# A change to a kernel

A Trainium2 kernel in raw Bass. Each change is traced through the code before it is run; then its result is given, and at the end why.

## The inputs

The reference program's inputs, by name, type and shape:

~~~text
x: float32 [16, 256, 256]
ctx_1024: float32 [16, 77, 256]
mask_BxS2_ik1: int32 [16, 77]
mask_Bx1xSxS2_ik1: int32 [16, 1, 256, 77]
g_xattn: float32 [4]
g_ffn: float32 [4]
L0_xattn_Wq: float32 [256, 256]
L0_xattn_bq: float32 [256]
L0_xattn_Wk: float32 [256, 256]
L0_xattn_bk: float32 [256]
L0_xattn_Wv: float32 [256, 256]
L0_xattn_bv: float32 [256]
L0_xattn_Wo: float32 [256, 256]
L0_xattn_bo: float32 [256]
L0_ffn_wq: float32 [256, 256]
L0_ffn_wk: float32 [256, 256]
L0_ffn_wv: float32 [256, 256]
L0_ffn_wo: float32 [256, 256]
L0_ffn_w_router: float32 [256, 8]
L0_ffn_wg: float32 [8, 256, 704]
L0_ffn_wu: float32 [8, 256, 704]
L0_ffn_wd: float32 [8, 704, 256]
L0_ffn_g1: float32 [256]
L0_ffn_g2: float32 [256]
L1_xattn_Wq: float32 [256, 1024]
L1_xattn_Wk: float32 [256, 1024]
L1_xattn_Wv: float32 [256, 1024]
L1_xattn_Wo: float32 [1024, 256]
L1_xattn_bo: float32 [256]
L1_ffn_weight_q: int8 [256, 256]
L1_ffn_weight_scale: float32 [256]
L1_ffn_bias: float32 [256]
L2_xattn_wq: float32 [256, 256]
L2_xattn_wk: float32 [256, 256]
L2_xattn_wv: float32 [256, 256]
L2_xattn_wo: float32 [256, 256]
L2_xattn_bq: float32 [256]
L2_xattn_bk: float32 [256]
L2_xattn_bv: float32 [256]
L2_xattn_bo: float32 [256]
L2_ffn_Wg: float32 [8, 256]
L2_ffn_W1: float32 [8, 512, 256]
L2_ffn_W2: float32 [8, 256, 512]
L2_ffn_W3: float32 [8, 512, 256]
L3_xattn_ln_g: float32 [256]
L3_xattn_ln_b: float32 [256]
L3_xattn_cln_g: float32 [256]
L3_xattn_cln_b: float32 [256]
L3_xattn_Wq: float32 [256, 1024]
L3_xattn_Wkv: float32 [256, 128]
L3_xattn_Wo: float32 [1024, 256]
L3_xattn_Wff1: float32 [256, 2048]
L3_xattn_Wff2: float32 [1024, 256]
L3_ffn_CB: float32 [256, 256]
L3_ffn_SCB: float32 [256]
L3_ffn_bias: float32 [256]
~~~

## The kernel

This version passes the check below. Parts that the changes do not touch are left out, as marked.

~~~python
from contextlib import ExitStack, contextmanager
import numpy as np
import concourse.bass as bass
from concourse import mybir
F32 = mybir.dt.float32
F16 = mybir.dt.float16
I32 = mybir.dt.int32
U32 = mybir.dt.uint32
ALU = mybir.AluOpType
ACT = mybir.ActivationFunctionType
AX = mybir.AxisListType
P = 128
BATCH, SEQ, DIM = 16, 256, 256
KEYS = 77
TOKENS = BATCH * SEQ
TILES = TOKENS // P
DC = DIM // P
HEADS = 16
# ... lines 19 to 41 left out
    def count(self, per, plus):
        if self.i is None:
            return per * self.off + plus
        assert per * (2 + self.off) + plus > 0, (per, self.off, plus)
        return self.i * (2 * per) + (per * self.off + plus)
def wait(eng, sem, value):
    if isinstance(value, int) and value <= 0:
        return
    eng.wait_ge(sem, value)
# ... lines 51 to 59 left out
def over_steps(eng, nu, fns, n=BATCH):
    def body(b):
        for j in range(nu):
            for fn in fns:
                for db in (-1, 0, 1, 2):
                    if (b + db).valid():
                        fn(b + db, j - db * nu)
    for b in (-2, -1, 0, 1):
        body(At(None, b, n))
    with eng.Fori(1, n // 2 - 1) as i:
        body(At(i, 0, n))
        body(At(i, 1, n))
    for b in (n - 2, n - 1, n):
        body(At(None, b, n))
# ... lines 74 to 82 left out
    c.ct = [sb(f"ctx_T_{p}", [P, DC, BATCH * KEYS], F16) for p in ("hi", "lo")]
# ... lines 84 to 103 left out
    c.bank = [ctx.enter_context(nc.psum_tensor(f"bank{i}", [P, 512], F32)) for i in range(8)]
    return c
def prepare(nc, c, names):
    with ExitStack() as ctx:
        cx = ctx.enter_context(nc.sbuf_tensor("ctx_rows", [KEYS, BATCH, DIM], F32))
        graw = ctx.enter_context(nc.sbuf_tensor("gates_raw", [P, 8], F32))
        sem = ctx.enter_context(stage_semaphores(nc, "prepare"))
        loaded_x, loaded_ctx, loaded_g = sem("loaded_x"), sem("loaded_ctx"), sem("loaded_g")
        const, selected = sem("const"), sem("selected")
        full, hi_done, free = sem("full"), sem("hi_done"), sem("free")
# ... lines 114 to 137 left out
        def _(pe):
            pe.wait_ge(selected, 2)
            pe.wait_ge(loaded_ctx, 16)
            for g in range(groups):
                d, b0 = g % DC, g // DC * 4
                wait(pe, free, g - 1)
# ... lines 144 to 159 left out
        def _(dve):
            for g in range(groups):
# ... lines 162 to 164 left out
                nc.vector.tensor_tensor(c.ct[1][:, d, cols], c.bank[g % 2][:, 0:4 * KEYS],
                                        c.ct[0][:, d, cols], ALU.subtract).then_inc(free, 1)
# ... lines 167 to 174 left out
def prep_weights(nc, c, pool, w):
# ... lines 176 to 185 left out
    if w.rows is not None:
        n = w.rows.shape[1]
        raw, lo = c.row_raw, c.row_lo
        pool.dma_start(raw[0:1, 0:n], w.rows).then_inc(w.row_dma, 16)
# ... lines 190 to 195 left out
        nc.gpsimd.tensor_copy(c.rows[w.slot][0:1, 0:n], raw[0:1, 0:n]).then_inc(w.row_step, 1)
        pool.wait_ge(w.row_step, m + 1)
        nc.gpsimd.tensor_tensor(lo[0:1, 0:n], raw[0:1, 0:n], c.rows[w.slot][0:1, 0:n],
                                ALU.subtract).then_inc(w.row_step, 1)
        pool.wait_ge(w.row_step, m + 2)
        pool.dma_start(c.rows[w.slot][1:2, 0:n], lo[0:1, 0:n]).then_inc(w.row_dma, 16)
        pool.wait_ge(w.row_dma, 32)
def split_chunk(nc, c, pool, w, k, chunks):
    o, n = chunks[k]
    src, scaled = c.w_stage[:, k % 2, 0:n], c.w_scaled[:, 0:n]
    hi, lo = (c.arena[w.slot][:, i, o:o + n] for i in range(2))
    factor = c.w_scale[:, 0:1].broadcast_to([P, n])
    pool.wait_ge(w.landed[k % 2], 16 * (k // 2 + 1))
    nc.gpsimd.tensor_tensor(hi, src, factor, ALU.mult).then_inc(w.step, 1)
    nc.gpsimd.tensor_tensor(scaled, src, factor, ALU.mult).then_inc(w.step, 1)
    pool.wait_ge(w.step, 3 * k + 2)
    nc.gpsimd.tensor_tensor(lo, scaled, hi, ALU.subtract).then_inc(w.step, 1)
# ... lines 213 to 219 left out
        sem = lambda n: ctx.enter_context(nc.semaphore(f"{tag}_{n}"))
# ... lines 221 to 234 left out
        for par in range(2):
            store(i * 2 + par, par)
            load(i * 2 + (par + 2), par)
    for par in range(2):
        store(e.chunks - 2 + par, par)
    for par in range(2):
        sp.wait_ge(e.stored[par], 16 * (e.chunks // 2))
def split_experts(nc, c, pool, e):
    factor = c.w_scale[:, 0:1].broadcast_to([P, STAGED])
    def chunk(k, par, pair, first):
        src, scaled, hi, lo = c.w_stage[:, par, :], c.w_scaled[:], c.e_split[:, par, 0, :], c.e_split[:, par, 1, :]
# ... lines 246 to 248 left out
        nc.gpsimd.tensor_tensor(hi, src, factor, ALU.mult).then_inc(e.step, 1)
        nc.gpsimd.tensor_tensor(scaled, src, factor, ALU.mult).then_inc(e.step, 1)
        pool.wait_ge(e.step, k * 3 + 2)
        nc.gpsimd.tensor_tensor(lo, scaled, hi, ALU.subtract).then_inc(e.step, 1)
        pool.wait_ge(e.step, k * 3 + 3)
    for par in range(2):
        chunk(par, par, 0, True)
    with pool.Fori(1, e.chunks // 2) as i:
        for par in range(2):
# ... lines 258 to 260 left out
        sem = ctx.enter_context(stage_semaphores(nc, tag))
# ... lines 262 to 291 left out
def three_products(nc, out, stationary, moving, first=True, last=True):
    (ah, al), (bh, bl) = stationary, moving
    nc.tensor.matmul(out, ah, bh, start=first, stop=False)
    nc.tensor.matmul(out, ah, bl, start=False, stop=False)
    return nc.tensor.matmul(out, al, bh, start=False, stop=last)
class Attention:
    def __init__(self, tag, kind, weights, gate=None, shared_kv=False, add_mask=None, clip_mask=None,
# ... lines 299 to 302 left out
        self.dh = 64 if kind == "cross64" else 16
        self.causal = kind == "self16"
        self.kw = P if self.causal else KEYS
        self.key_tiles = SEQ // P if self.causal else 1
        self.scale = self.dh ** -0.5 / (W_SCALE * W_SCALE)
# ... lines 308 to 319 stand in the diff
                self.fronts = [("xT", -8), ("q0", -7), ("q1", -6.5), ("q2", -6), ("q3", -5), ("k0", -4),
                               ("k1", -3), ("v0", -2.5), ("v1", -2)]
# ... lines 322 to 327 stand in the diff
        for t in range(2):
            last = max(i for i, u in enumerate(self.units) if u[0] == t)
            self.outs += [("turn", t, k, last + 4 + k) for k in range(parts)]
            self.outs += [("project", t, 0, last + 4 + parts)]
        self.no = len(self.outs)
def attention(nc, c, a, next_weights, experts=None):
    dh, kw, nu, nf, no, units = a.dh, a.kw, a.nu, a.nf, a.no, a.units
    nkt = a.key_tiles
    wide = a.kind == "cross64"
    v_heads = 1 if a.shared_kv else HEADS
    with ExitStack() as ctx:
        def sb(name, shape, dt):
            return ctx.enter_context(nc.sbuf_tensor(f"{a.tag}_{name}", shape, dt))
        sem = ctx.enter_context(stage_semaphores(nc, a.tag))
        xn = sb("xn", [P, 2, DIM], F32)
        xt = [sb(f"xT_{p}", [P, DC, SEQ], F16) for p in ("hi", "lo")]
        q_parts = ("hi", "lo") if wide else ("stack",)
        k_chunks = 1 if a.shared_kv else HEADS // 2
        qt = [[sb(f"qT_{p}{i}", [P, HEADS // 2, SEQ], F16) for p in q_parts] for i in range(2)]
        kt = [[sb(f"kT_{p}{i}", [P, k_chunks, kw * nkt], F16) for p in q_parts] for i in range(2)]
        v = [[sb(f"v_{p}{i}", [P, nkt, v_heads, dh + 1], F16) for p in ("hi", "lo")] for i in range(2)]
        e = [sb(f"exp{i}", [P, 512], F32) for i in range(2)]
        pt = [[sb(f"pT_{p}{i}", [P, 512], F16) for p in ("hi", "lo")] for i in range(2)]
# ... lines 351 to 354 left out
        ot = [sb(f"oT_{p}", [P, a.o_chunks, P], F16) for p in ("hi", "lo")]
# ... lines 356 to 359 left out
        if not wide:
            qs = sb("q_stack", [P, 2, HEADS, 4, 16], F16)
            ks = sb("k_stack", [P, nkt, HEADS, 4, 16], F16)
        if a.add_mask is not None:
            mask_i = sb("mask_i", [KEYS, BATCH], I32)
            mask_f = sb("mask_f", [KEYS, BATCH], F32)
            mask_h = sb("mask_h", [KEYS, BATCH], F16)
# ... lines 367 to 371 left out
        if a.causal:
            cos_t = sb("cos", [P, 2, 16], F32)
            sin_t = sb("sin", [P, 2, 16], F32)
            raw = [sb(f"raw{i}", [P, 2, HEADS, 16], F32) for i in range(2)]
            rot = [sb(f"rot{i}", [P, 2, HEADS, 16], F32) for i in range(2)]
            half = sb("rot_half", [P, 2, HEADS, 16], F32)
            future = sb("future", [P, P], F16)
# ... lines 379 to 385 stand in the diff
        t_full, p_hi, p_lo = sem("pT_full"), sem("hi"), sem("lo")
        pv_full, rden_done, norm_done = sem("pv_full"), sem("rden_done"), sem("norm_done")
        o_full, o_hi, o_free = sem("o_full"), sem("o_hi"), sem("o_free")
# ... lines 389 to 395 left out
        if wide and a.shared_kv:
            k_off, v_off, o_off, kn, vn = 2048, 2048 + 256, 2048 + 256 + 128, P, 64
        elif wide:
            k_off, v_off, o_off, kn, vn = 2048, 4096, 6144, 1024, 1024
# ... lines 400 to 407 stand in the diff
        turns = [x for x in a.outs if x[0] == "turn"]
        def blocks(u):
            t, h0, nh, kts = units[u]
            return [(i * len(kts) + j, h0 + 2 * i, k) for i in range(nh) for j, k in enumerate(kts)]
        def turned_w(m):
            return (m + 7) // 8 * 8
# ... lines 414 to 416 left out
        a.tables = 2 if a.causal else 0
        a.loads = a.tables + (1 if a.add_mask is not None else 0) + (2 if a.affine else 0)
        @block.gpsimd
        def _(pool):
# ... lines 421 to 424 left out
            if a.causal:
# ... lines 426 to 431 left out
            if not wide:
                const(nc.gpsimd.memset(qs[:, :, :, 3, :], 0.0))
                const(nc.gpsimd.memset(ks[:, :, :, 3, :], 0.0))
                if a.add_mask is not None:
                    const(nc.gpsimd.memset(qs[:, :, :, 3, 0:1], W_SCALE * W_SCALE))
            for i in range(2):
                const(nc.gpsimd.memset(v[i][0][:, :, :, dh:dh + 1], 1.0))
                const(nc.gpsimd.memset(v[i][1][:, :, :, dh:dh + 1], 0.0))
            if a.add_mask is not None:
                pool.wait_ge(loaded, 16 * a.loads)
                factor = -CLIP / (a.scale * W_SCALE * W_SCALE)
# ... lines 443 to 453 stand in the diff
                    nc.gpsimd.tensor_tensor(half[:, :, :, 0:8], raw[i][:, :, :, 8:16], table(sin_t, slice(0, 8)),
                                            ALU.mult).then_inc(rot_step, 1)
                    nc.gpsimd.tensor_tensor(half[:, :, :, 8:16], raw[i][:, :, :, 0:8], table(sin_t, slice(8, 16)),
                                            ALU.mult).then_inc(rot_step, 1)
# ... lines 458 to 464 stand in the diff
                        nc.gpsimd.tensor_tensor(st[:, :, :, blk, :], rot[i][:], st[:, :, :, 0, :],
                                                ALU.subtract).then_inc(stack_lo, 1)
            if a.causal:
                pool.wait_ge(loaded, 16 * a.loads)
                over_steps(pool, nu, (rotate,))
# ... lines 470 to 473 left out
        def _(sp):
            n = 0
            def load(dst, src):
                nonlocal n
                n += 1
                sp.dma_start(dst, src).then_inc(loaded, 16)
            if a.add_mask is not None:
                load(mask_i[:], a.add_mask)
            if a.causal:
# ... lines 483 to 491 left out
            if a.clip_mask is not None:
                def masks(b, s):
                    if s != -nu - 1:
# ... lines 495 to 498 left out
                over_steps(sp, nu, (masks,))
        @block.tensor
        def _(pe):
            if a.causal:
                pe.wait_ge(const_ready, 4)
            def scores(b, s):
                u = s + 1
                if not 0 <= u < nu:
                    return
# ... lines 508 to 514 stand in the diff
                    qp = [head_rows(x, h, q_cols) for x in qt[b.off % 2]]
                    kp = [head_rows(x, h, k_cols, a.shared_kv) for x in kt[b.off % 2]]
                    if wide:
                        last = three_products(nc, out, qp, kp)
                    else:
                        diagonal = a.causal and k == t
# ... lines 521 to 524 left out
            def turn_probs(b, s):
                u = s - 1
                if not 0 <= u < nu:
                    return
                wait(pe, exp_done, b.count(nu, u + 1))
                wait(pe, p_lo, b.count(nu, u - 1))
# ... lines 531 to 534 left out
            def times_v(b, s):
                u = s - 2
                if not 0 <= u < nu:
                    return
# ... lines 539 to 552 stand in the diff
                for n, (what, t, k, at) in enumerate(a.outs):
                    if at != s:
                        continue
                    wait(pe, o_free, b.count(no, n))
                    if what == "turn":
                        last_unit = max(i for i, u in enumerate(units) if u[0] == t)
                        wait(pe, norm_done, b.count(nu, last_unit + 1))
                        m = min(4, a.o_chunks)
                        for j in range(m):
                            ch = 4 * k + j
                            last = nc.tensor.transpose(o_bank[:, j * P:(j + 1) * P],
                                                       o[t][:, ch * P:(ch + 1) * P], c.ident[:])
                    else:
                        for ch in range(a.o_chunks):
                            last = three_products(nc, o_bank[:, 0:DIM], [x[:, ch, :] for x in ot],
                                                  weight(o_off + ch * DIM, DIM), first=ch == 0,
                                                  last=ch == a.o_chunks - 1 and not a.biased)
                        if a.biased:
                            last = nc.tensor.matmul(o_bank[:, 0:DIM], c.ones_rows[:], rows[:, 3 * DIM:4 * DIM],
                                                    start=False, stop=True)
                    last.then_inc(o_full, 1)
            def project_rows(out, lhs, off, n, width, bias=None, m=P):
                for d in range(DC):
                    last = three_products(nc, out, [x[d] for x in lhs], weight(off + d * width, n),
# ... lines 577 to 579 left out
                                            start=False, stop=True)
                return last
            def front(b, s, half=0):
# ... lines 583 to 589 stand in the diff
                        wait(pe, xn_ready, b.count(1, 1))
                        for d in range(DC):
                            for t in range(2):
                                col = (d * 2 + t) * P
                                last = nc.tensor.transpose(f_bank[:, col:col + P], xn[:, t, d * P:(d + 1) * P],
                                                           c.ident[:])
                    elif what == "q" or (a.causal and what in "kv"):
                        i = "qkv".index(what)
                        for t in range(2):
                            last = project_rows(f_bank[:, t * 256:t * 256 + 256], x_tile[t], i * 512, 256, 256,
                                                bias=i if a.biased else None)
                    elif what == "kv" and not wide:
                        kk = keys()
                        for i in (1, 2):
                            last = project_rows(f_bank[0:KEYS, (i - 1) * 256:i * 256], kk, i * 512, 256, 256,
                                                bias=i if a.biased else None, m=KEYS)
                    elif what == "kv":
                        kk = keys()
                        for d in range(DC):
                            last = three_products(nc, f_bank[:, 0:KEYS], weight(k_off + d * kn, P),
                                                  [x[d] for x in kk], first=d == 0, last=d == DC - 1)
                        last = project_rows(f_bank[0:KEYS, 128:128 + 64], kk, v_off, 64, 64)
# ... lines 612 to 639 left out
                    last.then_inc(f_full, 1)
            def early_front(b, s):
# ... lines 642 to 644 left out
        def _(act):
            if a.affine:
                act.wait_ge(loaded, 16 * a.loads)
            def probs_hi(b, s):
# ... lines 649 to 651 left out
                wait(act, t_full, b.count(nu, u + 1))
                wait(act, pv_full, b.count(nu, u - 1))
                nc.scalar.copy(pt[u % 2][0][0:kw, :], c.bank[2 + u % 2][0:kw, :]).then_inc(p_hi, 1)
            def exps(b, s):
                if not 0 <= s < nu:
                    return
                t, h0, nh, kts = units[s]
                wait(act, shift_done, b.count(nu, s + 1))
                wait(act, t_full, b.count(nu, s - 1))
# ... lines 661 to 666 left out
            def output(b, s):
                for n, (what, t, k, at) in enumerate(a.outs):
                    if at == s and what == "turn":
                        act.wait_ge(o_full, b.count(no, n + 1))
                        m = min(4, a.o_chunks)
                        nc.scalar.copy(ot[0][:, 4 * k:4 * k + m, :].rearrange("p c n -> p (c n)"),
                                       o_bank[:, 0:m * P]).then_inc(o_hi, 1)
# ... lines 674 to 682 stand in the diff
                                last = nc.scalar.activation(xf[:, d, :], f_bank[:, d * SEQ:(d + 1) * SEQ], ACT.Identity,
                                                            bias=norm_b[:, d:d + 1], scale=norm_g[:, d:d + 1])
                        else:
                            last = nc.scalar.copy(xt[0][:].rearrange("p d n -> p (d n)"), f_bank[:])
# ... lines 687 to 693 stand in the diff
                    elif what == "q":
                        for blk in (0, 2):
                            last = nc.scalar.copy(qs[:, :, :, blk, :],
                                                  f_bank[:].rearrange("p (t h d) -> p t h d", t=2, h=HEADS))
                        last.then_inc(f_hi, 1)
                    elif what == "kv" and not wide:
                        kf = f_bank[0:KEYS, 0:256].rearrange("p (h d) -> p h d", h=HEADS)
                        vf = f_bank[0:KEYS, 256:512].rearrange("p (h d) -> p h d", h=HEADS)
                        nc.scalar.copy(ks[0:KEYS, 0, :, 0, :], kf)
                        nc.scalar.copy(ks[0:KEYS, 0, :, 1, :], kf)
                        nc.scalar.copy(v[par][0][0:KEYS, 0, :, 0:dh], vf).then_inc(f_hi, 1)
                    elif what == "kv":
# ... lines 706 to 717 stand in the diff
                    elif what[0] == "k":
                        ch = 4 * int(what[1])
                        nc.scalar.copy(kt[par][0][:, ch:ch + 4, :].rearrange("p c n -> p (c n)"),
                                       f_bank[:, 0:4 * KEYS]).then_inc(f_hi, 1)
                    else:
                        h = 8 * int(what[1])
# ... lines 724 to 730 stand in the diff
                            for blk in blks:
                                last = nc.scalar.copy(st[:, :, :, blk, :], rot[i][:])
# ... lines 733 to 739 stand in the diff
            def maxima(b, s):
                u = s + 1
                if not 0 <= u < nu:
# ... lines 743 to 746 left out
                wait(dve, s_full, b.count(nu, u + 1))
                if a.clip_mask is not None:
                    if u == 0:
                        wait(dve, cm_ready, b.count(1, 1))
                    wait(dve, exp_done, b.count(nu, u - 1))
                    dst = clipped[:, u % 2, :].rearrange("p (h k) -> p h k", h=nh)
                    bound = CLIP / a.scale
                    upper = cm_u[:, b.off % 2, t, :].unsqueeze(1).broadcast_to([P, nh, KEYS])
                    nc.vector.scalar_tensor_tensor(out=dst, in0=src, scalar=-bound, in1=upper,
                                                   op0=ALU.max, op1=ALU.min).then_inc(clip_done, 1)
                    dve.wait_ge(clip_done, b.count(nu, u + 1))
                    src = dst
                nc.vector.tensor_reduce(top[:, u % 2, 0:nh], src, AX.X, ALU.max).then_inc(top_done, 1)
            def reciprocals(b, s):
                u = s - 3
# ... lines 762 to 768 stand in the diff
                u = s + 1
                if not 0 <= u < nu:
                    return
                nh = units[u][2]
                dve.wait_ge(top_done, b.count(nu, u + 1))
                nc.vector.tensor_scalar(shift[:, u % 2, 0:nh], top[:, u % 2, 0:nh], -a.scale, None,
                                        ALU.mult).then_inc(shift_done, 1)
            def normalise(b, s):
                u = s - 3
# ... lines 778 to 784 stand in the diff
                                        ALU.mult).then_inc(norm_done, 1)
            def probs_lo(b, s):
                u = s - 1
                if not 0 <= u < nu:
                    return
                dve.wait_ge(p_hi, b.count(nu, u + 1))
                nc.vector.tensor_tensor(pt[u % 2][1][0:kw, :], c.bank[2 + u % 2][0:kw, :], pt[u % 2][0][0:kw, :],
                                        ALU.subtract).then_inc(p_lo, 1)
            def output(b, s):
                for n, (what, t, k, at) in enumerate(a.outs):
                    if at != s:
                        continue
                    if what == "turn":
                        i = [x for x in turns].index((what, t, k, at))
                        m = min(4, a.o_chunks)
                        dve.wait_ge(o_hi, b.count(len(turns), i + 1))
                        nc.vector.tensor_tensor(ot[1][:, 4 * k:4 * k + m, :].rearrange("p c n -> p (c n)"),
                                                o_bank[:, 0:m * P],
                                                ot[0][:, 4 * k:4 * k + m, :].rearrange("p c n -> p (c n)"),
                                                ALU.subtract).then_inc(o_free, 1)
# ... lines 805 to 807 left out
                    if a.store == "x":
                        nc.vector.scalar_tensor_tensor(out=c.x[:, tile, :], in0=o_bank[:, 0:DIM],
                                                       scalar=c.gates_w[:, a.gate:a.gate + 1], in1=c.x[:, tile, :],
                                                       op0=ALU.mult, op1=ALU.add).then_inc(o_free, 1)
                    elif a.store == "h+":
                        nc.vector.scalar_tensor_tensor(out=c.h[:, tile, :], in0=o_bank[:, 0:DIM],
                                                       scalar=1.0 / W_SCALE ** 2, in1=c.h[:, tile, :],
                                                       op0=ALU.mult, op1=ALU.add).then_inc(o_free, 1)
                    else:
                        nc.vector.tensor_scalar(c.h[:, tile, :], o_bank[:, 0:DIM], 1.0 / W_SCALE ** 2, None,
                                                ALU.mult).then_inc(o_free, 1)
            def front(b, s, half=0):
                par = b.off % 2
                if s == -nu - 1 and not half:
                    for t in range(2):
                        tile = b.count(2, t)
                        args = (c.mv[:, tile, 0:1], c.rstd[:, bass.ds(tile, 1)])
                        last = nc.vector.tensor_scalar(xn[:, t, :], c.x[:, tile, :], *args, ALU.subtract, ALU.mult)
                        if t == 1:
                            last.then_inc(xn_ready, 1)
                        if a.store == "h+":
                            r1 = c.rstd1[:, bass.ds(tile, 1)]
# ... lines 830 to 843 stand in the diff
                        flat = xf[:].rearrange("p d n -> p (d n)")
# ... lines 845 to 862 stand in the diff
                        nc.vector.tensor_tensor(ks[0:KEYS, 0, :, 2, :], kf, ks[0:KEYS, 0, :, 0, :], ALU.subtract)
                        if a.add_mask is not None:
# ... lines 865 to 888 stand in the diff
                i = b.off % 2
                dve.wait_ge(cm_landed[i], b.count(8, 16 - 8 * i))
                nc.vector.tensor_scalar(cm_t[:, i], cm_i[:, i], 0, NEG_BIG, ALU.is_equal, ALU.mult).then_inc(cm_step, 1)
                dve.wait_ge(cm_step, b.count(1, 1))
# ... lines 893 to 899 stand in the diff
        sb = lambda n, sh, dt: ctx.enter_context(nc.sbuf_tensor(f"{tag}_{n}", sh, dt))
        sem = ctx.enter_context(stage_semaphores(nc, tag))
        w8 = sb("w_int8", [P, DC, DIM // 4], I32)
        w = sb("w_f16", [P, DC, DIM], F16)
# ... lines 904 to 907 left out
        xq = [sb(f"xq{i}", [P, 2, DIM], F16) for i in range(2)]
        xqt = [sb(f"xqT{i}", [P, DC, SEQ], F16) for i in range(2)]
# ... lines 910 to 924 left out
        def _(dve):
            def quantise(b, s):
# ... lines 927 to 949 left out
                nc.vector.tensor_scalar(xq[i][:], qb[:], ROUND, None, ALU.subtract).then_inc(step, 1)
# ... lines 951 to 999 left out
        def _(act):
            def copy(b, s):
                if s != -1:
                    return
                i = b.off % 2
                act.wait_ge(turned, b.count(1, 1))
                wait(act, product, b.count(1, -1))
                nc.scalar.copy(xqt[i][:].rearrange("p d n -> p (d n)"),
                               c.bank[i][:].bitcast(F16)[:, 0:2 * SEQ]).then_inc(copied, 1)
            over_steps(act, 1, (copy,))
def scaled_linear(nc, c, tag, gate, weights):
    with ExitStack() as ctx:
        sb = lambda n, sh, dt: ctx.enter_context(nc.sbuf_tensor(f"{tag}_{n}", sh, dt))
        sem = ctx.enter_context(stage_semaphores(nc, tag))
        s_row, b_row = sb("scale_row", [P, DIM], F32), sb("bias_row", [P, DIM], F32)
        xn = [sb(f"xn{i}", [P, 2, DIM], F32) for i in range(2)]
        xt = [[sb(f"xT_{p}{i}", [P, DC, SEQ], F16) for p in ("hi", "lo")] for i in range(2)]
# ... lines 1017 to 1028 left out
        def _(dve):
# ... lines 1030 to 1038 left out
            def split(b, s):
# ... lines 1040 to 1042 left out
                hi, lo = (x[:].rearrange("p d n -> p (d n)") for x in xt[i])
                dve.wait_ge(hi_done, b.count(1, 1))
                nc.vector.tensor_tensor(lo, c.bank[i][:], hi, ALU.subtract).then_inc(lo_done, 1)
# ... lines 1046 to 1064 left out
        def _(act):
            def copy(b, s):
                if s != -1:
                    return
                i = b.off % 2
                act.wait_ge(turned, b.count(1, 1))
                nc.scalar.copy(xt[i][0][:].rearrange("p d n -> p (d n)"), c.bank[i][:]).then_inc(hi_done, 1)
# ... lines 1072 to 1098 left out
def norm_context(nc, c, tag, gain, shift):
    with ExitStack() as ctx:
        sb = lambda n, sh, dt: ctx.enter_context(nc.sbuf_tensor(f"{tag}_{n}", sh, dt))
        sem = ctx.enter_context(stage_semaphores(nc, tag))
# ... lines 1103 to 1119 left out
        def _(dve):
# ... lines 1121 to 1127 left out
            for k in range(BATCH):
                nc.vector.tensor_scalar(cx[:, k, :], cx[:, k, :], mv[:, k, 0:1], rstd[:, k:k + 1],
                                        ALU.subtract, ALU.mult).then_inc(normed, 1)
            for grp in range(groups):
# ... lines 1132 to 1136 left out
                nc.vector.tensor_tensor(c.ct[1][:, d, cols], scaled[:, grp % 2, :], c.ct[0][:, d, cols],
                                        ALU.subtract).then_inc(lo_done, 1)
# ... lines 1139 to 1167 left out
        self.tag, self.weights, self.nh, self.gate = tag, weights, hidden, gate
        self.norm_g, self.norm_b, self.experts, self.steps, self.dynamic = norm_g, norm_b, experts, steps, dynamic
def gated_ff(nc, c, f, next_weights=None, r=None):
    nh, n_steps, routed = f.nh, f.steps, f.experts is not None
    with ExitStack() as ctx:
        sb = lambda n, sh, dt: ctx.enter_context(nc.sbuf_tensor(f"{f.tag}_{n}", sh, dt))
        sem = ctx.enter_context(stage_semaphores(nc, f.tag))
        xn = [sb(f"rows{i}", [P, 2, DIM], F32) for i in range(2)]
        xt = [[sb(f"xT_{p}{i}", [P, DC, SEQ], F16) for p in ("hi", "lo")] for i in range(2)]
        silu = [sb(f"silu{i}", [P, SEQ], F32) for i in range(2)]
        prod = [sb(f"prod{i}", [P, SEQ], F32) for i in range(2)]
        g = [[sb(f"g_{p}{i}", [P, nh, SEQ], F16) for p in ("hi", "lo")] for i in range(2)]
# ... lines 1180 to 1321 left out
        def _(act):
# ... lines 1323 to 1330 left out
            def hi(b, s):
# ... lines 1332 to 1337 left out
                nc.scalar.copy(g[b.off % 2][0][:, j, :], prod[j % 2][:]).then_inc(g_hi, 1)
# ... lines 1339 to 1352 left out
        def _(dve):
# ... lines 1354 to 1360 left out
            def lo(b, s):
# ... lines 1362 to 1366 left out
                nc.vector.tensor_tensor(lo_part, prod[j % 2][:], hi_part, ALU.subtract).then_inc(g_lo, 1)
# ... lines 1368 to 1382 left out
            def rows_lo(b, s):
# ... lines 1384 to 1392 left out
                nc.vector.tensor_tensor(lo_part, src, hi_part, ALU.subtract).then_inc(x_free, 1)
            def update(b, s):
                if s != nh + 3:
                    return
                dve.wait_ge(down_full, b.count(1, 1))
                bank = c.bank[4 + b.off % 2]
                two = bass.ds(b.count(2, 0), 2)
                if not routed:
                    nc.vector.scalar_tensor_tensor(out=y[b.off % 2][:], in0=bank[:].rearrange("p (t d) -> p t d", t=2),
                                                   scalar=1.0 / W_SCALE, in1=c.h[:, two, :],
                                                   op0=ALU.mult, op1=ALU.add).then_inc(y_done, 1)
                    dve.wait_ge(y_done, b.count(1, 1))
                    nc.vector.scalar_tensor_tensor(out=c.x[:, two, :], in0=y[b.off % 2][:], scalar=c.gates[:, f.gate:f.gate + 1],
                                                   in1=c.x[:, two, :], op0=ALU.mult, op1=ALU.add).then_inc(bank_free, 1)
                else:
                    wait(dve, added, b.count(32, -16))
                    nc.vector.tensor_copy(to_rows[b.off % 2][:], r.slot_token[:, bass.ds(b.count(2, 0), 2)])
                    for t in range(2):
                        last = nc.vector.tensor_scalar(y[b.off % 2][:, t, :], bank[:, t * DIM:(t + 1) * DIM],
                                                       r.slot_weight[:, bass.ds(b.count(2, t), 1)], None, ALU.mult)
                    last.then_inc(bank_free, 1)
# ... lines 1414 to 1425 left out
        sem = ctx.enter_context(stage_semaphores(nc, tag))
# ... lines 1427 to 1448 left out
def router_scores(nc, c, r, tag, source, weight_off, slot, norm_g, norm_b, next_weights):
    with ExitStack() as ctx:
        sb = lambda n, sh, dt: ctx.enter_context(nc.sbuf_tensor(f"{tag}_{n}", sh, dt))
        sem = ctx.enter_context(stage_semaphores(nc, tag))
        xn = [sb(f"xn{i}", [P, 2, DIM], F32) for i in range(2)]
        xf = [sb(f"xT_f32{i}", [P, DC, SEQ], F32) for i in range(2)]
        xt = [[sb(f"xT_{p}{i}", [P, DC, SEQ], F16) for p in ("hi", "lo")] for i in range(2)]
# ... lines 1456 to 1483 left out
        def _(dve):
# ... lines 1485 to 1499 left out
            def split(b, s):
# ... lines 1501 to 1504 left out
                hi, lo = (x[:].rearrange("p d n -> p (d n)") for x in xt[i])
                dve.wait_ge(copied, b.count(1, 1))
                wait(dve, product, b.count(1, -1))
                nc.vector.tensor_copy(hi, src).then_inc(hi_done, 1)
                dve.wait_ge(hi_done, b.count(1, 1))
                nc.vector.tensor_tensor(lo, src, hi, ALU.subtract).then_inc(lo_done, 1)
# ... lines 1511 to 1561 left out
        self.eng, self.sem, self.n = eng, sem, 0
# ... lines 1563 to 1585 left out
        self.before = sb("before", [P, P], F16)
        self.count = sb("count", [P, P], F32)
# ... lines 1588 to 1594 left out
        sem = inner.enter_context(stage_semaphores(nc, f"{tag}_constants"))
# ... lines 1596 to 1660 left out
def slot_tables(nc, c, r, tag, choices, columns, spread, gate):
# ... lines 1662 to 1667 left out
    with ExitStack() as ctx:
        sb = lambda nm, sh, dt: ctx.enter_context(nc.sbuf_tensor(f"{tag}_{nm}", sh, dt))
        sem = ctx.enter_context(stage_semaphores(nc, tag))
        col, lane = sb("col", [P, n], F32), sb("slot_lane", [P, n], F32)
        value = sb("value", [P, n, values], F32)
        half = sb("half", [P, n], F16)
# ... lines 1674 to 1681 left out
        def _(dve):
# ... lines 1683 to 1695 left out
            for g in range(n_groups):
                i, at = g % 2, slice(g * group, (g + 1) * group)
# ... lines 1698 to 1732 left out
        sem = ctx.enter_context(stage_semaphores(nc, tag))
# ... lines 1734 to 1756 left out
def pick_two(nc, c, r, tag):
    with ExitStack() as ctx:
        sem = ctx.enter_context(stage_semaphores(nc, tag))
# ... lines 1760 to 1762 left out
        def _(dve):
# ... lines 1764 to 1776 left out
            nc.vector.tensor_tensor(r.s[2][:], r.s[1][:], r.s[0][:], ALU.subtract).then_inc(gap_ready, 1)
# ... lines 1778 to 1791 left out
        sem = ctx.enter_context(stage_semaphores(nc, tag))
# ... lines 1793 to 1848 left out
def take_top(nc, c, r, tag):
    with ExitStack() as ctx:
        sb = lambda n: ctx.enter_context(nc.sbuf_tensor(f"{tag}_{n}", [P, EXPERTS], F32))
        sem = ctx.enter_context(stage_semaphores(nc, tag))
        above, room, sums, total = sb("above"), sb("room"), sb("sums"), sb("sums_all")
# ... lines 1854 to 1858 left out
        def _(dve):
# ... lines 1860 to 1862 left out
            nc.vector.tensor_tensor(tiled(r.t[0][:]), tiled(r.scores[:]), over_tiles(r.top[:]),
                                    ALU.subtract).then_inc(gap_ready, 1)
# ... lines 1865 to 1871 left out
            nc.vector.tensor_reduce(sums[:], by_expert(r.t[0][:]), AX.X, ALU.add).then_inc(sums_ready, 1)
# ... lines 1873 to 1877 left out
        def _(pool):
# ... lines 1879 to 1881 left out
            nc.gpsimd.partition_all_reduce(total[:], sums[:], P, bass.bass_isa.ReduceOp.add).then_inc(sums_done, 1)
# ... lines 1883 to 2025 left out
~~~

## The check

Each version is built for the chip and then run in the instruction-level simulator with its race detector on. The run must end, and the outputs must be finite and agree with the reference within bounds. A version can fail by a data race, a semaphore race, a deadlock, NaN or inf, wrong values, a read of memory that it has not written, or a refusal by the build. The simulator fills memory that was never written with NaN and refuses most reads of bytes that still belong to an earlier tile.

## Change 1, to the kernel above

~~~diff
--- before.py
+++ after.py
@@ -308,12 +308,12 @@
         if self.causal:
             self.units = [(0, h, 4, [0]) for h in (0, 1, 8, 9)]
             self.units += [(1, h, 2, [0, 1]) for h in (0, 1, 4, 5, 8, 9, 12, 13)]
-            self.fronts = [("xT", -12), ("q", -11), ("k", -10), ("v", -9),
-                           ("qT0", -6), ("qT1", -5), ("kT0", -3), ("kT1", -2)]
+            self.fronts = [("xT", -12), ("q", -10), ("k", -9), ("v", -8),
+                           ("qT0", -6), ("qT1", -5), ("kT0", -4), ("kT1", -3)]
         else:
             self.units = [(t, h, 4, [0]) for t in range(2) for h in (0, 1, 8, 9)]
             if self.dh == 16:
-                self.fronts = [("xT", -8), ("q", -7), ("kv", -6), ("qT0", -5), ("qT1", -4), ("kT", -3)]
+                self.fronts = [("xT", -8), ("kv", -7), ("q", -6), ("kT", -5), ("qT0", -4), ("qT1", -3)]
             elif self.shared_kv:
                 self.fronts = [("xT", -8), ("q0", -7), ("q1", -6), ("q2", -5), ("q3", -4), ("kv", -3)]
             else:
@@ -322,6 +322,14 @@
         self.q_and_k = len(self.fronts) - (2 if self.dh == 64 and not self.shared_kv else 0)
         self.nu = len(self.units)
         self.nf = len(self.fronts)
+        self.front_banks = 1 if self.dh == 64 else 2
+        self.lag = self.front_banks - 1
+        place = {what: n for n, (what, at) in enumerate(self.fronts)}
+        self.sources = {"q": place["xT"]}
+        if self.causal:
+            self.sources.update(k=place["xT"], v=place["xT"])
+        elif self.dh == 16:
+            self.sources.update(kT=place["kv"], qT0=place["q"], qT1=place["q"])
         self.o_chunks = HEADS * self.dh // P
         parts = max(1, self.o_chunks // 4)
         self.outs = []
@@ -379,7 +387,8 @@
             big_id = sb("big_id", [P, P], F16)
         loaded, const_ready, setup_step = sem("loaded"), sem("const_ready"), sem("setup_step")
         xn_ready = sem("xn_ready")
-        f_full, f_hi, f_free = sem("f_full"), sem("f_hi"), sem("f_free")
+        f_full, f_hi = sem("f_full"), sem("f_hi")
+        f_free = [sem(f"f_free{i}") for i in range(a.front_banks)]
         s_full = sem("scores_full")
         clip_done = sem("clip_done")
         top_done, shift_done, exp_done = sem("top_done"), sem("shift_done"), sem("exp_done")
@@ -400,8 +409,11 @@
         else:
             k_off, v_off, o_off, kn, vn = 512, 1024, 1536, 256, 256
         qn = 1024 if wide else 256
-        f_bank, o_bank = c.bank[6], c.bank[7]
-        f_bank_h = f_bank[:].bitcast(F16)
+        f_banks, o_bank = (c.bank[6], c.bank[5])[:a.front_banks], c.bank[7]
+        pv_bank = [c.bank[4], c.bank[5]] if wide else [c.bank[4][:, 0:256], c.bank[4][:, 256:512]]
+        def emptied(b, n):
+            nb = a.front_banks
+            return f_free[n % nb], b.count(nf // nb, n // nb + 1)
         both = [n for n, _ in a.fronts if n in ("xT", "q", "kv", "v", "q0", "q1", "q2", "q3", "k0", "k1", "v0", "v1")]
         if a.causal:
             both = ["xT", "v"]
@@ -443,11 +455,11 @@
                 const(nc.gpsimd.tensor_scalar(mask_f[:], mask_i[:], factor, 1.0, ALU.mult, ALU.mult))
                 const(nc.gpsimd.tensor_scalar(mask_h[:], mask_f[:], 1.0, 0.0, ALU.mult, ALU.add))
             def rotate(b, s):
-                for i, at in enumerate((-11, -10)):
+                for i, at in enumerate((-9, -8)):
                     if at != s:
                         continue
                     n = lambda k: b.count(8, 4 * i + k)
-                    pool.wait_ge(f_free, b.count(nf, i + 2))
+                    pool.wait_ge(*emptied(b, i + 1))
                     wait(pool, stack_hi, b.count(2, i - 1))
                     table = lambda x, r: x[:, :, r].unsqueeze(2).broadcast_to([P, 2, HEADS, 16 if r == slice(0, 16) else 8])
                     nc.gpsimd.tensor_tensor(rot[i][:], raw[i][:], table(cos_t, slice(0, 16)), ALU.mult).then_inc(rot_step, 1)
@@ -458,7 +470,7 @@
                     pool.wait_ge(rot_step, n(3))
                     nc.gpsimd.tensor_tensor(rot[i][:], rot[i][:], half[:], ALU.add).then_inc(rot_step, 1)
                     pool.wait_ge(rot_step, n(4))
-                for i, at in enumerate((-8, -6)):
+                for i, at in enumerate((-7, -5)):
                     if at == s:
                         st, blk = ((qs, 1), (ks, 2))[i]
                         pool.wait_ge(stack_hi, b.count(2, i + 1))
@@ -508,7 +520,8 @@
                 t, h0, nh, kts = units[u]
                 wait(pe, clip_done if a.clip_mask is not None else exp_done, b.count(nu, u - 1))
                 if u == 0:
-                    wait(pe, f_free, b.count(nf, a.q_and_k))
+                    for n in range(a.front_banks):
+                        wait(pe, *emptied(b, a.q_and_k - 1 - n))
                 for blk, h, k in blocks(u):
                     out = c.bank[u % 2][:, blk * kw:(blk + 1) * kw]
                     q_cols, k_cols = slice(t * P, (t + 1) * P), slice(k * kw, (k + 1) * kw)
@@ -539,14 +552,14 @@
                 t, h0, nh, kts = units[u]
                 wait(pe, p_lo, b.count(nu, u + 1))
                 if u == 0:
-                    wait(pe, f_free, b.count(nf, nf))
+                    wait(pe, *emptied(b, nf - 1))
                 wait(pe, norm_done, b.count(nu, u - 1))
                 ph, pl = pt[u % 2]
                 for blk, h, k in blocks(u):
                     i = (h - h0) // 2
                     vh, vl = (x[0:kw, k, 0 if a.shared_kv else h, :] for x in v[b.off % 2])
                     pp = (ph[0:kw, blk * P:(blk + 1) * P], pl[0:kw, blk * P:(blk + 1) * P])
-                    last = three_products(nc, c.bank[4 + u % 2][:, i * (dh + 1):(i + 1) * (dh + 1)], pp, (vh, vl),
+                    last = three_products(nc, pv_bank[u % 2][:, i * (dh + 1):(i + 1) * (dh + 1)], pp, (vh, vl),
                                           first=k == kts[0], last=k == kts[-1])
                 last.then_inc(pv_full, 1)
             def output(b, s):
@@ -583,7 +596,11 @@
                 for n, (what, at) in enumerate(a.fronts):
                     if at != s - half:
                         continue
-                    wait(pe, f_free, b.count(nf, n))
+                    wait(pe, *emptied(b, n - a.front_banks))
+                    if a.front_banks > 1 and what in a.sources:
+                        wait(pe, *emptied(b, a.sources[what]))
+                    f_bank = f_banks[n % a.front_banks]
+                    f_bank_h = f_bank[:].bitcast(F16)
                     x_tile = [[[x[:, d, t * P:(t + 1) * P] for d in range(DC)] for x in xt] for t in range(2)]
                     keys = lambda: [[x[:, d, bass.ds(b.count(KEYS, 0), KEYS)] for d in range(DC)] for x in c.ct_now]
                     if what == "xT":
@@ -674,9 +691,11 @@
             def front(b, s, half=0):
                 par = b.off % 2
                 for n, (what, at) in enumerate(a.fronts):
-                    if at != s - half or what in ("qT1", "kT1"):
+                    if at != s - half - a.lag or what in ("qT1", "kT1"):
                         continue
                     act.wait_ge(f_full, b.count(nf, n + 1))
+                    f_bank, free = f_banks[n % a.front_banks], f_free[n % a.front_banks]
+                    f_bank_h = f_bank[:].bitcast(F16)
                     if what == "xT":
                         if a.affine:
                             for d in range(DC):
@@ -687,7 +706,7 @@
                         last.then_inc(f_hi, 1)
                     elif a.causal and what in ("q", "k"):
                         i = "qk".index(what)
-                        nc.scalar.copy(raw[i][:].rearrange("p t h d -> p (t h d)"), f_bank[:]).then_inc(f_free, 1)
+                        nc.scalar.copy(raw[i][:].rearrange("p t h d -> p (t h d)"), f_bank[:]).then_inc(free, 1)
                     elif a.causal and what == "v":
                         nc.scalar.copy(v[par][0][:, :, :, 0:dh],
                                        f_bank[:].rearrange("p (t h d) -> p t h d", t=2, h=HEADS)).then_inc(f_hi, 1)
@@ -706,12 +725,12 @@
                         nc.scalar.copy(kt[par][0][:, 0, :], f_bank[:, 0:KEYS])
                         nc.scalar.copy(v[par][0][0:KEYS, 0, 0, 0:dh], f_bank[0:KEYS, 128:192]).then_inc(f_hi, 1)
                     elif what[:2] == "qT":
-                        nc.scalar.copy(qt[par][0][:, :, 0:P], f_bank_h.rearrange("p (c n) -> p c n", n=P)).then_inc(f_free, 1)
+                        nc.scalar.copy(qt[par][0][:, :, 0:P], f_bank_h.rearrange("p (c n) -> p c n", n=P)).then_inc(free, 1)
                     elif what == "kT0":
-                        nc.scalar.copy(kt[par][0][:, :, 0:P], f_bank_h.rearrange("p (c n) -> p c n", n=P)).then_inc(f_free, 1)
+                        nc.scalar.copy(kt[par][0][:, :, 0:P], f_bank_h.rearrange("p (c n) -> p c n", n=P)).then_inc(free, 1)
                     elif what == "kT":
                         nc.scalar.copy(kt[par][0][:, :, :],
-                                       f_bank_h[:, 0:8 * turned_w(KEYS)].rearrange("p (c n) -> p c n", c=8)[:, :, 0:KEYS]).then_inc(f_free, 1)
+                                       f_bank_h[:, 0:8 * turned_w(KEYS)].rearrange("p (c n) -> p c n", c=8)[:, :, 0:KEYS]).then_inc(free, 1)
                     elif what[0] == "q":
                         ch = 2 * int(what[1])
                         nc.scalar.copy(qt[par][0][:, ch:ch + 2, :].rearrange("p c n -> p (c n)"), f_bank[:]).then_inc(f_hi, 1)
@@ -724,7 +743,7 @@
                         nc.scalar.copy(v[par][0][0:KEYS, 0, h:h + 8, 0:dh],
                                        f_bank[0:KEYS, :].rearrange("p (h d) -> p h d", h=8)).then_inc(f_hi, 1)
                 if a.causal and not half:
-                    for i, at in enumerate((-8, -6)):
+                    for i, at in enumerate((-7, -5)):
                         if at == s:
                             act.wait_ge(rot_step, b.count(8, 4 * i + 4))
                             st, blks = ((qs, (0, 2)), (ks, (0, 1)))[i]
@@ -733,7 +752,7 @@
                             last.then_inc(stack_hi, 1)
             def early_front(b, s):
                 front(b, s, 0.5)
-            over_steps(act, nu, (exps, early_front, probs_hi, output, front))
+            over_steps(act, nu, (exps, early_front, probs_hi, output, front) if wide else (exps, probs_hi, front, output))
         @block.vector
         def _(dve):
             dve.wait_ge(const_ready, a.consts)
@@ -762,7 +781,7 @@
                 if not 0 <= u < nu:
                     return
                 nh = units[u][2]
-                sums = c.bank[4 + u % 2][:, 0:nh * (dh + 1)].rearrange("p (h d) -> p h d", h=nh)[:, :, dh]
+                sums = pv_bank[u % 2][:, 0:nh * (dh + 1)].rearrange("p (h d) -> p h d", h=nh)[:, :, dh]
                 wait(dve, pv_full, b.count(nu, u + 1))
                 nc.vector.reciprocal(rden[:, u % 2, 0:nh], sums).then_inc(rden_done, 1)
             def shifts(b, s):
@@ -778,7 +797,7 @@
                 if not 0 <= u < nu:
                     return
                 t, h0, nh, kts = units[u]
-                heads = c.bank[4 + u % 2][:, 0:nh * (dh + 1)].rearrange("p (h d) -> p h d", h=nh)[:, :, 0:dh]
+                heads = pv_bank[u % 2][:, 0:nh * (dh + 1)].rearrange("p (h d) -> p h d", h=nh)[:, :, 0:dh]
                 dve.wait_ge(rden_done, b.count(nu, u + 1))
                 nc.vector.tensor_tensor(o[t][:].rearrange("p (h d) -> p h d", d=dh)[:, h0:h0 + 2 * nh - 1:2, :], heads,
                                         rden[:, u % 2, 0:nh].unsqueeze(2).broadcast_to([P, nh, dh]),
@@ -830,14 +849,16 @@
                             nc.vector.tensor_scalar(c.h[:, tile, :], c.x[:, tile, :], args[0], r1,
                                                     ALU.subtract, ALU.mult)
                 for n, (what, at) in enumerate(a.fronts):
-                    if at != s - half:
+                    if at != s - half - a.lag:
                         continue
+                    f_bank, free = f_banks[n % a.front_banks], f_free[n % a.front_banks]
+                    f_bank_h = f_bank[:].bitcast(F16)
                     if what in ("qT0", "kT0", "kT") or (a.causal and what in ("q", "k")):
                         continue
                     if what in ("qT1", "kT1"):
                         dve.wait_ge(f_full, b.count(nf, n + 1))
                         dst = (qt if what[0] == "q" else kt)[par][0]
-                        nc.vector.tensor_copy(dst[:, :, P:2 * P], f_bank_h.rearrange("p (c n) -> p c n", n=P)).then_inc(f_free, 1)
+                        nc.vector.tensor_copy(dst[:, :, P:2 * P], f_bank_h.rearrange("p (c n) -> p c n", n=P)).then_inc(free, 1)
                         continue
                     dve.wait_ge(f_hi, b.count(len(both), both.index(what) + 1))
                     if what == "xT" and a.affine:
@@ -845,18 +866,18 @@
                         nc.vector.tensor_copy(xt[0][:].rearrange("p d n -> p (d n)"), flat).then_inc(setup_step, 1)
                         dve.wait_ge(setup_step, b.count(1, 1))
                         nc.vector.tensor_tensor(xt[1][:].rearrange("p d n -> p (d n)"), flat,
-                                                xt[0][:].rearrange("p d n -> p (d n)"), ALU.subtract).then_inc(f_free, 1)
+                                                xt[0][:].rearrange("p d n -> p (d n)"), ALU.subtract).then_inc(free, 1)
                     elif what == "xT":
                         nc.vector.tensor_tensor(xt[1][:].rearrange("p d n -> p (d n)"), f_bank[:],
-                                                xt[0][:].rearrange("p d n -> p (d n)"), ALU.subtract).then_inc(f_free, 1)
+                                                xt[0][:].rearrange("p d n -> p (d n)"), ALU.subtract).then_inc(free, 1)
                     elif what == "v" and a.causal:
                         nc.vector.tensor_tensor(v[par][1][:, :, :, 0:dh],
                                                 f_bank[:].rearrange("p (t h d) -> p t h d", t=2, h=HEADS),
-                                                v[par][0][:, :, :, 0:dh], ALU.subtract).then_inc(f_free, 1)
+                                                v[par][0][:, :, :, 0:dh], ALU.subtract).then_inc(free, 1)
                     elif what == "q":
                         nc.vector.tensor_tensor(qs[:, :, :, 1, :],
                                                 f_bank[:].rearrange("p (t h d) -> p t h d", t=2, h=HEADS),
-                                                qs[:, :, :, 0, :], ALU.subtract).then_inc(f_free, 1)
+                                                qs[:, :, :, 0, :], ALU.subtract).then_inc(free, 1)
                     elif what == "kv" and not wide:
                         kf = f_bank[0:KEYS, 0:256].rearrange("p (h d) -> p h d", h=HEADS)
                         vf = f_bank[0:KEYS, 256:512].rearrange("p (h d) -> p h d", h=HEADS)
@@ -865,24 +886,24 @@
                             col = mask_h[:, bass.ds(b.count(1, 0), 1)]
                             nc.vector.tensor_copy(ks[0:KEYS, 0, :, 3, 0], col.broadcast_to([KEYS, HEADS]))
                         nc.vector.tensor_tensor(v[par][1][0:KEYS, 0, :, 0:dh], vf, v[par][0][0:KEYS, 0, :, 0:dh],
-                                                ALU.subtract).then_inc(f_free, 1)
+                                                ALU.subtract).then_inc(free, 1)
                     elif what == "kv":
                         nc.vector.tensor_tensor(kt[par][1][:, 0, :], f_bank[:, 0:KEYS], kt[par][0][:, 0, :], ALU.subtract)
                         nc.vector.tensor_tensor(v[par][1][0:KEYS, 0, 0, 0:dh], f_bank[0:KEYS, 128:192],
-                                                v[par][0][0:KEYS, 0, 0, 0:dh], ALU.subtract).then_inc(f_free, 1)
+                                                v[par][0][0:KEYS, 0, 0, 0:dh], ALU.subtract).then_inc(free, 1)
                     elif what[0] == "q":
                         ch = 2 * int(what[1])
                         hi, lo = (x[:, ch:ch + 2, :].rearrange("p c n -> p (c n)") for x in qt[par])
-                        nc.vector.tensor_tensor(lo, f_bank[:], hi, ALU.subtract).then_inc(f_free, 1)
+                        nc.vector.tensor_tensor(lo, f_bank[:], hi, ALU.subtract).then_inc(free, 1)
                     elif what[0] == "k":
                         ch = 4 * int(what[1])
                         hi, lo = (x[:, ch:ch + 4, :].rearrange("p c n -> p (c n)") for x in kt[par])
-                        nc.vector.tensor_tensor(lo, f_bank[:, 0:4 * KEYS], hi, ALU.subtract).then_inc(f_free, 1)
+                        nc.vector.tensor_tensor(lo, f_bank[:, 0:4 * KEYS], hi, ALU.subtract).then_inc(free, 1)
                     else:
                         h = 8 * int(what[1])
                         hi, lo = (x[0:KEYS, 0, h:h + 8, 0:dh] for x in v[par])
                         nc.vector.tensor_tensor(lo, f_bank[0:KEYS, :].rearrange("p (h d) -> p h d", h=8), hi,
-                                                ALU.subtract).then_inc(f_free, 1)
+                                                ALU.subtract).then_inc(free, 1)
             def clip_bounds(b, s):
                 if a.clip_mask is None or s != -nu:
                     return
@@ -893,7 +914,8 @@
                 nc.vector.tensor_scalar(cm_u[:, i], cm_t[:, i], CLIP / a.scale, None, ALU.add).then_inc(cm_ready, 1)
             def early_front(b, s):
                 front(b, s, 0.5)
-            over_steps(dve, nu, (maxima, shifts, early_front, reciprocals, normalise, probs_lo, output, front, clip_bounds))
+            over_steps(dve, nu, (maxima, shifts, early_front, reciprocals, normalise, probs_lo, output, front, clip_bounds)
+                       if wide else (maxima, shifts, reciprocals, normalise, probs_lo, front, output, clip_bounds))
 def quantized_linear(nc, c, tag, gate, next_weights):
     ROUND = 12582912.0
     with ExitStack() as ctx:
~~~

### Trace

1. The diff, hunk by hunk.
 - `fronts`: causal becomes xT −12, q −10, k −9, v −8, qT0 −6, qT1 −5, kT0 −4, kT1 −3. dh=16 cross becomes xT −8, kv −7, q −6, kT −5, qT0 −4, qT1 −3. The wide lists stay.
 - New `front_banks` (2 for dh 16, else 1), `lag` and `sources`.
 - `f_free` becomes a list of semaphores, one per bank.
 - `f_banks` = bank 6 and bank 5. `pv_bank` puts both pv slots in bank 4 when narrow. `emptied(b, n)` returns a semaphore and a count.
 - `rotate`: steps −9, −8 and −7, −5. Scores, times_v and front on the tensor engine get new waits.
 - ACT and DVE fronts run one step later (`a.lag`), pick the bank by n, and their order in `over_steps` changes.

2. `emptied`. For nf=8, nb=2: semaphore n%2, count 4·b + n//2 + 1. Front n of step b is release number n//2+1 on its own semaphore, so the count is exact. For nf=6: 3 per step. For n negative, n=−2 gives semaphore 0 and count 4b+0, the previous step's n=6; n=−1 gives (−1)//2+1 = 0 and semaphore 1, the previous n=7. For b=0 that is 0, and `wait` skips it. For wide, nb=1: emptied(n−1) is nf·b+n, the old count. The assert in `count` for symbolic i: per·(2+off)+plus with plus ≥ 0 is positive.

3. Parity of semaphore increments. Does each front increment its bank's `free` once? ACT: causal q, k, qT0, kT0, kT. DVE: xT, v, qT1, kT1, kv, q (cross). Causal n: xT0, q1, k2, v3, qT0 4, qT1 5, kT0 6, kT1 7. Semaphore 0 gets xT (DVE), k (ACT), qT0 (ACT), kT0 (ACT). Semaphore 1 gets q (ACT), v (DVE), qT1 (DVE), kT1 (DVE).
 Two engines increment one semaphore, so is each increment ordered against the next? The matmul writing front n+2 waits for `emptied(n)`, and the reader of n+2 waits for `f_full` of n+2. So increments per semaphore are serial: n's release, then PE's wait, then the fill, then the next release.

4. `f_hi` counts and `both`. DVE waits `both.index(what)+1` of `len(both)`. Cross `both` follows `a.fronts`: xT, kv, q; ACT handles them in the order of `fronts`, and all three increment `f_hi`. Causal: xT, v. Both agree.

5. `f_full` is one counter, `b.count(nf, n+1)`. PE issues fronts in order of steps across units. Are fronts of step b+1 and step b interleaved? `over_steps` passes s = j − db·nu: for nu=12, fronts at −12..−1 run under db=1, the whole preceding step. At j=0 of step b, s=−12 is b+1's xT. Causal fronts run from −12 to −3, all within one db. With lag, ACT/DVE handle −11..−2, again inside db=1. Cross nu=8: −8..−3 and −7..−2. The counter is monotone in step order.

6. DVE's `xn` production is at s = −nu−1 (db=2, last j), before xT on PE at −nu. What frees `xn`? The DVE `front` writes xn of step b+1 at s=−nu−1, after PE transposes of b. DVE has by then handled all fronts of the earlier step, including `f_hi` of its xT, which follows `f_full`. So the order holds.

7. `xt` reuse. ACT (or DVE behind ACT's `f_hi`, when affine) copies the next xT into `xt[0]` after PE's `f_full` for xT of b+1. PE runs in order and PE's f_full increments complete in order, so its earlier reads of `xt` by q, k, v matmuls are done. The old code relied on the same chain: `f_full` n+1 of b+1 implies all nf of b.

8. New data dependencies, causal. Old fronts waited on `f_free` at count n, so all prior fronts were emptied. Now front n waits n−2, plus `sources`.
 - q (n=1): waits emptied(−1) and emptied(0)=xT lo. ACT's `xf` (or hi, when not affine) precedes DVE's lo through `f_hi`. Good.
 - k (2): emptied(0). v (3): emptied(1) and xT. Good.
 - qT0 (4): reads `qs`, made by ACT `stack_hi` and Pool `stack_lo`. Those PE lines (612–639) are left out; they must wait stack_lo for the earlier code to be right, as nothing else ordered Pool's write.
 - qT1 (5), kT0 (6), kT1 (7) likewise.

9. Cross. q (n=2) waits emptied(0), which is also its source. kv (n=1) reads c.ct_now, not xt, so no xT wait is needed. kT (3) waits emptied(1), its source kv, covering all of DVE's `ks` writes if DVE completes in order: the `free` increment sits on the last, the v subtraction. The earlier `ks` block 2 and block 3 writes are prior instructions of the same strict FIFO engine. qT0 (4) waits emptied(2) = q. qT1 (5) waits emptied(3) and emptied(2). Closed.

10. Overwriting of `qs` and `ks` (single-buffered). Cross: ACT writes `qs` of b+1 after f_full n=2 of b+1, which follows PE's qT transposes of b. ACT writes `ks` after f_full of kv of b+1, after kT of b. DVE writes follow f_hi. Closed. Causal: ACT's stack copy at −7 waits rot_step of b+1, which follows emptied q of b+1, which follows PE's q fill, which follows all of b's turns.

11. Causal rotate timing and `raw`. ACT copies q at step −10+1=−9, k at −8. Pool rotate i=0 at −9 waits `emptied(b,1)` = q; i=1 at −8 waits emptied(b,2)=k. `i+1` matches n. `raw[i]` rewritten next step: after f_full of q of b+1, after PE's qT of b, after stack_lo, after rotation. `half` is shared in order by Pool's own rot_step waits; Pool's ordering for `half` at i=1 follows wait n(4) of i=0. `rot[i]` overwritten: Pool waits stack_hi count 2b+i−1. For i=0 that is 2b−1... count(2,−1) = 2(b−1)+1, the previous q stack. Pool's own stack_lo at −7 waits stack_hi, and reads `rot` before, by the chain given for `raw[i]`, which Pool's wait on `emptied` closes. Unchanged.

12. Deadlock on order within engines. ACT at step −9 (causal): order exps, probs_hi, front, output. Front q needs f_full q, issued by PE at −10, which needs xT freed by DVE at −11. Stack at −7 on ACT: within front after the fronts loop; at s=−7 ACT handles v (−8+1) first, then waits rot_step 4, by Pool at −9. Pool needs raw copied at −9. Fine. At −5, stack ks: ACT handles qT0 (−6+1=−5) first, needing PE's qT0 at −6, which needs stack_lo for q: Pool at −7. Then the rot_step 8 wait: Pool at −8. Fine. Pool at −5 waits stack_hi 2. PE at −4: kT0 needs stack_lo by Pool at −5, which needs ACT at −5. ACT's step −5 also includes exps/probs of step b−1 at s'=7, which need PE's work at earlier units. kT0 on ACT at −3, kT1 on DVE at −2.

13. Scores at s=−1 (u=0) wait emptied(q_and_k−1) and −2: both banks' last, n=7 and n=6; cross n=5, 4. DVE frees kT1 at −2; PE scores of u=0 run at s=−1. Since qT and kT releases at n ≤ 5 precede on their semaphores, all are covered. Times_v waits emptied(nf−1), n=7, semaphore 1 at 4: includes v (n=3, semaphore 1). Cross: kv n=1, semaphore 1; nf−1=5, semaphore 1. Covered. For wide, q_and_k−1 with nb=1 gives the old count, and nf−1 gives nf. Equal.

14. `qt`/`kt`/`v` double buffers by parity. `qt[par]` for b+2 is written while b+1 runs; scores of b finished before b+1's. ACT writing qT0 of b+2 after PE f_full there: PE issues it long after scores of b. `v` of b+2: causal ACT writes v at b+2 s=−7, that is b+1 j=5; PE reads v of b in times_v up to u=11, at b s=13, i.e. b+1 j=1. f_full for v (PE at j=4) follows. Cross nu=8: kv at −7, i.e. j=1 of b+1; times_v u=7 of b runs at s=9, i.e. j=1 too, db=−1. For narrow ACT, `(exps, probs_hi, front, output)` runs probs_hi first. At j=2 probs_hi has u=1 of b+1 and waits pv_full at count(nu, 0), which is every times_v of b. ACT then handles kv (lag 1 puts it at j=2). The overwrite of `v[par]` is ordered even if PE issues front before times_v.

15. Step budget for fronts on PE, when narrow: each waits for a release made one step earlier or sooner. Cross kT at −5 needs kv, handled at −6; qT1 at −3 needs kT, handled at −4. Causal kT1 at −3 needs qT1, handled at −4. No cycle is visible.

16. Bank 4 shared by both pv slots, narrow kinds. `pv_bank[u % 2]` gives columns 0–255 and 256–511 of one 2 KiB bank. Widths are nh·17 ≤ 68 columns, so bytes do not overlap. Does `start` damage the other half? It clears only bits, and each group (inner loop over k) closes before the next opens, so finished sums stay.

17. Does anything keep PE out of bank 4 while DVE reads it? PE's times_v(u), at s=u+2, waits p_lo u+1 and norm_done at count(nu, u−1), so only normalise(u−2) is done. DVE's reciprocals(u−1) and normalise(u−1) also run at s=u+2, after pv_full(u−1).
 Take u=3: PE needs norm_done 2 (units 0, 1) and p_lo 4. DVE gives p_lo 4 at s=4, after normalise(1). At s=5 PE writes bank 4 columns 256 up for u=3, while DVE, once pv_full is 3, reads columns 0–67 of bank 4 for u=2. PE's other printed waits by then, exp_done and p_lo among them, do not imply norm_done 3. The old code had banks 4 and 5 here, so the same distance of two was safe.

18. The Trainium skill's page on PSUM says a TensorE write and a VectorE read in one bank and quadrant at once raise a collision even at disjoint columns, and must be guarded by bank. Both use 128 partitions, so the quadrants coincide. This repeats for every unit of every narrow attention.

19. Weighing. Counts, sources, lag and buffer reuse close. The one open place is bank 4: times_v(u) against reciprocal and normalise of u−1, which no printed wait orders. The bytes are disjoint, so a check at byte level would let it by; a check by bank would not. The forecast is a PSUM bank conflict, met first in the first narrow attention.

Verdict before the run: it fails with a data race (chance of passing: 35 in 100).

### Result

The version failed with a data race.

~~~text
PsumBankConflict: PSUM bank conflict (core 0): DVE READ(bank4) and the earlier PE WRITE(bank4) both use PSUM bank 4, partitions 0-31, and nothing orders them: the earlier instruction is PE instruction #176 and engine DVE is only synchronized with PE instructions through #160.
Prior Instruction I-702 :  PE Matmult out=[dt.float32@bank4_set+307:[[512, 128], [1, 17]]] in=[dt.float16@a0_v_hi0_set+119:[[272, 77], [1, 17]], dt.float16@a0_pT_lo1_set+384:[[512, 77], [1, 128]]] start_tensor_calc=False stop_tensor_calc=True tile_size=(128, 128) tile_position=(0, 0)  update:S[a0_pv_full]++1
Current Instruction I-3062 : DVE Reciprocal wait:S[a0_pv_full]>=1 out=[dt.float32@a0_rden_set:[[8, 128], [1, 4]]] in=[dt.float32@bank4_set+16:[[512, 128], [17, 4]]]  update:S[a0_rden_done]++1
~~~

## Trying a fix

Step 17 found this. PE #176 is the last `times_v(1)` matmul: `bank4` offset 307 is 256 + 3·17. The DVE `Reciprocal` reads unit 0 from offset 16, ordered only through #160 by `pv_full>=1`. `times_v(u)` must wait for `normalise(u - 1)` when narrow.

~~~diff
--- before.py
+++ after.py
@@ -554,5 +554,5 @@
                 if u == 0:
                     wait(pe, *emptied(b, nf - 1))
-                wait(pe, norm_done, b.count(nu, u - 1))
+                wait(pe, norm_done, b.count(nu, u - 1 if wide else u))
                 ph, pl = pt[u % 2]
                 for blk, h, k in blocks(u):
~~~

Count nu·b + u covers `normalise(u - 1)`, so every DVE read of `bank4` precedes the next PE write; `pv_full` orders the other direction. DVE may first need `scores(u + 3)` from the same step, so a deadlock would follow if the left-out PE order put `times_v` ahead of `scores`; that is unlikely. Wide keeps its distance of two. The causal fronts, not reached by the first run, remain the larger risk. Chance of passing: 82 in 100.

The patched version passed the check.

The passing run, in the simulator and not on a chip, confirms the cure. The cause's "ordered only through #160 by `pv_full>=1`" is off: #160 is likely the last score matmul of unit 4, awaited through `s_full` in `maxima`, though left-out lines bear on that count. Given up, narrow only: unit u's products overlapping `normalise(u - 1)`. Returning bank 5 to the products would also serve, at the cost of the second front bank.

## Why change 1 failed

The rule goes by bank and quadrant, not by bytes, as the Trainium skill's PSUM page has it. Before the change `c.bank[4 + u % 2]` kept neighbouring units in different banks, so a wait two units back sufficed. On a chip, accesses that overlap in time would raise `PSUM_COLLISION` and mostly give wrong reads, even at disjoint columns.

The trace in hindsight. The forecast was right. Step 17 decided it and step 18 gave the bank rule.

Two overstatements. Step 1 has the ACT and DVE fronts run one step later and their order in `over_steps` change, which holds only when narrow: for wide, `lag` is 0 and the order stays. Step 18 says "This repeats for every unit", but unit 0 of the first step has no earlier unit whose read it could meet.

Step 19's doubt about a check at byte level is settled: the checker reports disjoint columns. Steps 8 and 12 rested on left-out `stack_lo` waits; the patched version's pass agrees with them, in the simulator only.

To carry over. When a change folds two alternating PSUM banks into halves of one, recheck every wait whose distance assumed two banks. Accesses by two engines to the two halves must be ordered wherever they share a 32-partition quadrant, disjoint columns or not; here a matmul into one half must wait until VectorE has finished reading the other half.
